# A change to a kernel

A Trainium2 kernel in raw Bass. Each change is traced through the code before it is run; then its result is given, and at the end why.

## The inputs

From the reference program:

~~~python
kernel_name = 'mk_macaron_d1_jaxref_r8_43d6f5'
~~~

The reference program's inputs, by name, type and shape:

~~~text
L0_attn_x: float32 [4, 1024, 256]
L0_attn_w_q: float32 [256, 256]
L0_attn_w_k: float32 [256, 256]
L0_attn_w_v: float32 [256, 256]
L0_attn_w_o: float32 [256, 256]
L0_attn_gate: float32 [1]
L0_attn_memories: float32 [4, 256, 256]
L0_attn_memory_norms: float32 [4, 256]
L0_ffn_w_gate: float32 [1024, 256]
L0_ffn_w_up: float32 [1024, 256]
L0_ffn_w_down: float32 [256, 1024]
~~~

## The kernel

This version passes the check below. Parts that the changes do not touch are left out, as marked.

~~~python
from contextlib import ExitStack
import concourse.bass as bass
from concourse import mybir
F32 = mybir.dt.float32
F32R = mybir.dt.float32r
BF16 = mybir.dt.bfloat16
ALU = mybir.AluOpType
ACT = mybir.ActivationFunctionType
AX = mybir.AxisListType
P = 128
B, S, D, F = 4, 1024, 256, 1024
HEADS, HD, MEM = 16, 16, 4
# ... lines 13 to 15 left out
CW = CT * P
CHUNKS = TILES // CT
DK = D // P
FK = F // P
# ... lines 20 to 33 left out
class Tally:
    def __init__(self, sem, credit=0, step=1):
        self.sem, self.credit, self.step = sem, credit, step
    def after(self, i):
        return (i + (self.credit + 1)) * self.step
    def give(self, eng):
        if self.credit:
            eng.sem_inc(self.sem, self.credit * self.step)
# ... lines 42 to 162 left out
    return sum(n is not None for steps in turn_list for _, _, n in steps)
# ... lines 164 to 173 left out
def build(nc, x, wg, wu, wd, wq, wk, wv, wo, memT, norms, gate, out):
    ctx = ExitStack()
    with ctx:
        def sem(name):
            return ctx.enter_context(nc.semaphore(name))
# ... lines 179 to 190 left out
        r_dram = nc.dram_tensor("o_sums", [B, HEADS, S], F32, kind="Internal").ap()
        o_dram = nc.dram_tensor("o_groups", [B, GROUPS, GH, 2, HD, S], F32, kind="Internal").ap()
        X = sb("X", [P, TILES, D])
        wgs, wus = pair("wg", [P, DK, F]), pair("wu", [P, DK, F])
        wds = pair("wd", [P, FK, D])
        wos = pair("wo", [P, DK, D])
        ident = sb("ident", [P, P])
        ident_b = sb("ident_b", [P, P], BF16)
        ones_b = sb("ones_b", [P, GH * S // P], BF16)
        mean_w = sb("mean_w", [P, P])
        xT = pair("xT", [P, DK, CW])
        xn = sb("xn", [P, CT, D])
        ln_sb = {tag: (sb("stats" + tag, [P, CT, 6]), sb("mv" + tag, [P, CT, 2]),
                       sb("veps" + tag, [P, CT]), sb("rstd" + tag, [P, CT])) for tag in ("_f", "_p")}
        neg_half = sb("neg_half", [P, CT])
        gate_sb = sb("gate_sb", [P, 1])
        gate_e = sb("gate_e", [P, 1])
        gate_d = sb("gate_d", [P, 1])
        g_mem = sb("g_mem", [P, 1])
        g_loc = sb("g_loc", [P, 1])
        with ExitStack() as att:
            mwo = pair("mwo", [P, DK, MEM * D], att)
            wqs, wks, wvs = (pair(n, [P, DK, D], att) for n in ("wq", "wk", "wv"))
            with ExitStack() as r:
                wqkvo_raw = sb("wqkvo_raw", [P, 4, DK, D], F32, r)
                memT_raw = sb("memT_raw", [P, MEM, DK, D], F32, r)
                wd_raw = sb("wd_raw", [P, FK, D], F32, r)
                with ExitStack() as r2:
                    wg_raw, wu_raw = sb("wg_raw", [P, DK, F], F32, r2), sb("wu_raw", [P, DK, F], F32, r2)
                memTs = pair("memTs", [P, MEM, DK, D], r)
            sig = pair("sig", [P, DK, S], att)
            xTp = pair("xTp", [P, DK, CW], att)
            elu = sb("elu", [P, DK, CW], F32, att)
            rest = sb("rest", [P, 2, CW], F32, att)
            part = [sb(f"part_{n}", [P, 2, CW], BF16, att) for n in "hml"]
            va = sb("va", [P, VA, HEADS, VW], F32, att)
            nrm = pair("nrm", [P, DK, MEM], att)
            nrm_raw = sb("nrm_raw", [P, DK, MEM], F32, att)
            rawT_sb = elu[0:MEM, 0, :]
            sums = sb("sums", [MEM, 2], F32, att)
            total = sb("total", [MEM, 1], F32, att)
            sums_d = sb("sums_d", [MEM, MEM], F32, att)
            rawc = sb("rawc", [P, BT, MEM], F32, att)
            rinv = sb("rinv", [P, BT, MEM], F32, att)
            rel = sb("rel", [P, MEM], F32, att)
            rmax = sb("rmax", [P, 1], F32, att)
            rexp = sb("rexp", [P, MEM], F32, att)
            rsum = sb("rsum", [P, 1], F32, att)
            rnorm = sb("rnorm", [P, 1], F32, att)
            wmem = sb("wmem", [P, MEM], F32, att)
            coef = sb("coef", [P, BT, MEM], F32, att)
            silu = sb("silu", [P, 2, CW], F32, att)
            gT = pair("gT", [P, FK, CW], att)
        with ExitStack() as r:
            Q, K, Vg = ([None] * GROUPS for _ in range(3))
            def slot(g):
                Q[g] = sb(f"Q{g}", [P, 2, GH, CW], BF16, r)
                K[g] = sb(f"K{g}", [P, GH, S], BF16, r)
                Vg[g] = sb(f"Vg{g}", [P, BT, GH * VW], F32, r)
            for g in (2, 3):
                slot(g)
            Osb = sb("Osb", [P, 2, CW], F32, r)
            den = sb("den", [P, HEADS * S // P], F32, r)
            with ExitStack() as f2:
                oT = pair("oT", [P, DK, CW], f2)
                o_in = sb("o_in", [P, 2, DK, CW], F32, f2)
                gated2 = sb("gated2", [P, 2, CW], F32, f2)
            slot(1)
            PT = sb("PT", [P, 2 * GH, CW], F32, r)
            slot(0)
            mask = sb("mask", [P, GH, P], BF16, r)
            mask_f = sb("mask_f", [P, P], F32, r)
            part_mx = sb("part_mx", [P, 2, 2 * MX, SLOTS], F32, r)
            rmx = sb("rmx", [P, 2, 2 * MX], F32, r)
            mx_rest = sb("mx_rest", [CT * GH, 2, P], F32, r)
            mx_part = [sb(f"mx_{n}", [CT * GH, 2, P], BF16, r) for n in "hml"]
        big = [ctx.enter_context(nc.psum_tensor(f"big{i}", [P, 2 * CW], F32)) for i in range(2)]
        bank = [ctx.enter_context(nc.psum_tensor(f"bank{i}", [P, CW], F32)) for i in range(4)]
        def half(i):
            return big[i // 2][:, (i % 2) * CW:(i % 2 + 1) * CW]
# ... lines 271 to 276 stand in the diff
        wd_hi, wd_lo = sem("wd_hi"), sem("wd_lo")
        class Ln:
            def __init__(self, tag, xT):
                self.xT = xT
                self.stats, self.mv, self.veps, self.rstd = ln_sb[tag]
                self.st_done, self.mv_done = sem("st_done" + tag), sem("mv_done" + tag)
                self.ve_done, self.rs_done = sem("ve_done" + tag), sem("rs_done" + tag)
                self.xn_done, self.xTr_done = sem("xn_done" + tag), sem("xTr_done" + tag)
                self.xh_done, self.xl_done = sem("xh_done" + tag), sem("xl_done" + tag)
        ln_f, ln_p = Ln("_f", xT), Ln("_p", xTp)
        class Ffn:
            def __init__(self, tag):
                self.second = tag == "2"
                self.g_ready, self.u_ready = Tally(sem("g_ready" + tag)), Tally(sem("u_ready" + tag))
                self.silu_done = Tally(sem("silu_done" + tag), 2)
                self.mul_done = Tally(sem("mul_done" + tag), 2)
                self.hi_done = Tally(sem("hi_done" + tag))
                self.lo_done = Tally(sem("lo_done" + tag), 2)
                self.gated = gated2 if self.second else silu
                self.d_ready = Tally(sem("d_ready" + tag), 1)
                self.x_done = Tally(sem("x_done" + tag), 2)
                if self.second:
                    self.o_in = Tally(sem("o_in_done"), 0, 16)
                    self.o_div = Tally(sem("o_div"))
                    self.oh, self.ol = Tally(sem("oh")), Tally(sem("ol"))
                    self.stored = sem("out_stored")
            def down_at(self, c):
                return c * (2 * CT) + (CT if is_last(c) else 2 * CT)
            def proj_at(self, c):
                return 0 if first(c) else c * (2 * CT) - CT
        ffn1, ffn2 = Ffn("1"), Ffn("2")
        sp_hi, sp_lo, mwo_ready = sem("sp_hi"), sem("sp_lo"), Tally(sem("mwo_ready"))
        mwo_hi, mwo_lo = sem("mwo_hi"), Tally(sem("mwo_lo"), 2)
        gate_step = sem("gate_step")
        va_ones = sem("va_ones")
        qk_ready = Tally(sem("qk_ready"))
        ph_done, rest_done = Tally(sem("ph_done")), Tally(sem("rest_done"), 4)
        pm_done, pl_done = Tally(sem("pm_done")), Tally(sem("pl_done"), 4)
        part_out = [Tally(sem(f"part_out{o}"), 1, 48) for o in range(2)]
        min_done, qe_done = Tally(sem("min_done")), Tally(sem("qe_done"))
        sf_done, sh_done, sl_done = Tally(sem("sf_done"), 2), Tally(sem("sh_done")), Tally(sem("sl_done"), 2)
        v_ready, v_free = Tally(sem("v_ready")), Tally(sem("v_free"))
        va_out = [Tally(sem(f"va_out{t}"), 1, 16) for t in range(CT)]
        raw_ready, raw_step = Tally(sem("raw_ready")), sem("raw_step")
        rawT_done, raw_turned = Tally(sem("rawT_done")), Tally(sem("raw_turned"))
        rel_ready, rexp_done, rmax_done = Tally(sem("rel_ready")), Tally(sem("rexp_done")), Tally(sem("rmax_done"))
        am_ready, am_done = Tally(sem("am_ready")), Tally(sem("am_done"), 2)
        am_step = sem("am_step")
        stack_in = [Tally(sem(f"stack_in{g}"), 0, 16 * 19) for g in range(GROUPS)]
        k_ones = [sem(f"k_ones{g}") for g in range(GROUPS)]
        ones_ok, ones_out = sem("ones_ok"), sem("ones_out")
        s_ready, ring_free = Tally(sem("s_ready")), Tally(sem("ring_free"))
        slots_ok, mx_done = sem("slots_ok"), Tally(sem("mx_done"))
        st_ready, p_done = Tally(sem("st_ready")), Tally(sem("p_done"), 2)
        masked, pv_done = Tally(sem("masked")), Tally(sem("pv_done"), 2)
        mT_ready = Tally(sem("mT_ready"), 1)
        mh_done = Tally(sem("mh_done"))
        mm_done, ml_done = Tally(sem("mm_done")), Tally(sem("ml_done"))
        mrow_in = [Tally(sem(f"mrow_in{i}"), 1, 16 * 3) for i in range(2)]
        o_out = Tally(sem("o_out"), 1)
        O_out = [Tally(sem(f"O_out{qc}"), 1, 16) for qc in range(2)]
        def apart(eng):
            eng.nop(nofuse=True)
        def dve_stats(dve, ln, n, chunk):
            if not first(n):
                dve.wait_ge(ln.mv_done, n * CT)
                dve.wait_ge(ln.ve_done, n)
                apart(dve)
            for t in range(CT):
                if first(n) and t % 2 == 0:
                    dve.wait_ge(x0_in[t // 2], 16)
                dve.bn_stats(ln.stats[:, t, :], X[:, chunk * CT + t, :]).then_inc(ln.st_done, 1)
            for t in range(CT):
                dve.wait_ge(ln.st_done, n * CT + (t + 1))
                apart(dve)
                dve.bn_aggr(ln.mv[:, t, :], ln.stats[:, t, :]).then_inc(ln.mv_done, 1)
        def pool_rstd(pool, ln, n):
            pool.wait_ge(ln.mv_done, n * CT + CT)
            if not first(n):
                pool.wait_ge(ln.rs_done, n)
# ... lines 357 to 362 left out
        def dve_norm(dve, ln, n, chunk):
# ... lines 364 to 366 left out
            for t in range(CT):
                dve.tensor_scalar(xn[:, t, :], X[:, chunk * CT + t, :], ln.mv[:, t, 0:1], ln.rstd[:, t:t + 1],
                                  ALU.subtract, ALU.mult).then_inc(ln.xn_done, 1)
# ... lines 370 to 386 left out
        def pe_first_up(pe):
            for w, dst, ready, free in ((wgs, half(0), ffn1.g_ready, ffn1.silu_done),
                                        (wus, half(2), ffn1.u_ready, ffn1.mul_done)):
# ... lines 390 to 398 left out
        def dve_xT(dve, ln, n, at):
            for k in range(DK):
                dve.wait_ge(ln.xh_done, n * DK + (k + 1))
                dve.tensor_tensor(ln.xT[1][:, k, :], at[k][:, :], ln.xT[0][:, k, :].bitcast(F32),
                                  ALU.subtract).then_inc(ln.xl_done, 1)
# ... lines 404 to 414 left out
        def pe_up(pe, f, c, j):
            i = c * FK + j
# ... lines 417 to 422 left out
        def pe_ffn_up(pe, f, c, more):
            for j in range(1 if first(c) else 0, FK):
                pe_up(pe, f, c, j)
        def pe_down(pe, f, c, t, dst):
            for j in range(FK):
                if t == 0:
                    pe.wait_ge(f.lo_done.sem, f.lo_done.after(c * FK + j))
                for n, (a, b) in enumerate(((0, 0), (0, 1), (1, 0))):
                    last = pe.matmul(dst, gT[a][:, j, t * P:(t + 1) * P], wds[b][:, j, :],
                                     start=j == 0 and n == 0, stop=j == FK - 1 and n == 2)
# ... lines 433 to 453 left out
        def act_silu(act, f, c, j):
            i = c * FK + j
            act.wait_ge(f.g_ready.sem, f.g_ready.after(i))
            free = f.mul_done if f.second else f.lo_done
            act.wait_ge(free.sem, free.after(i - 2))
            act.activation(silu[:, j % 2, :], up_bank(f, c, j)[0], ACT.Silu).then_inc(f.silu_done.sem, 1)
        def act_hi(act, f, c, j):
            act.wait_ge(f.mul_done.sem, f.mul_done.after(c * FK + j))
            if j == 0:
                act.wait_ge(f.d_ready.sem, f.d_ready.after(c * 2 * CT + (CT - 1) if f.second else c * CT - 1))
            act.activation(gT[0][:, j, :], f.gated[:, j % 2, :], ACT.Copy).then_inc(f.hi_done.sem, 1)
        def act_ffn(act, f, c, n_next):
            for j in range(FK):
# ... lines 467 to 471 left out
            act_hi(act, f, c, FK - 1)
# ... lines 473 to 486 left out
        def dve_proj_lo(dve, f, c):
            for k in range(DK):
                dve.wait_ge(f.oh.sem, f.oh.after(c * DK + k))
                dve.tensor_tensor(oT[1][:, k, :], o_in[:, 0, k, :], oT[0][:, k, :].bitcast(F32),
                                  ALU.subtract).then_inc(f.ol.sem, 1)
# ... lines 492 to 496 left out
        def dve_mul(dve, f, c, j):
            i = c * FK + j
            dve.wait_ge(f.silu_done.sem, f.silu_done.after(i))
            dve.wait_ge(f.u_ready.sem, f.u_ready.after(i))
            dve.wait_ge(f.lo_done.sem, f.lo_done.after(i - 2))
            dve.tensor_tensor(f.gated[:, j % 2, :], silu[:, j % 2, :], up_bank(f, c, j)[1],
                              ALU.mult).then_inc(f.mul_done.sem, 1)
        def dve_ffn(dve, f, c, n_next, next_chunk):
            for j in range(FK):
# ... lines 506 to 529 left out
        def pool_lo(pool, f, c, j):
            pool.wait_ge(f.hi_done.sem, f.hi_done.after(c * FK + j))
            pool.tensor_tensor(gT[1][:, j, :], f.gated[:, j % 2, :], gT[0][:, j, :].bitcast(F32),
                               ALU.subtract).then_inc(f.lo_done.sem, 1)
        def pool_ffn(pool, f, c, n_next):
            for j in range(FK):
                pool_lo(pool, f, c, j)
# ... lines 537 to 575 left out
        def _(sp):
# ... lines 577 to 648 left out
            sp.wait_ge(ffn1.d_ready.sem, ffn1.d_ready.after(CHUNKS * CT - 1))
# ... lines 650 to 682 left out
                             ).then_inc(r_out.sem, 16)
            def store_o(G, qc):
                sp.wait_ge(o_out.sem, o_out.after(2 * G + qc))
                sp.dma_start(o_dram[G // GROUPS, G % GROUPS, :, :, :, qc * CW:(qc + 1) * CW].rearrange(
                    "h r e q -> (h r e) q"), Osb[:, qc, :]).then_inc(O_out[qc].sem, 16)
            def core_turn(b, last=False):
                plan = turns(last)
                for g in range(GROUPS):
                    G = b * GROUPS + g
                    if G:
                        store_o(G - 1, 1)
                    if not (last and g > 0):
                        if not first(G):
                            sp.wait_ge(pv_done.sem, pv_done.after(G * NQ - 1))
                        load(*after_groups(b, g, 3))
                    if not (last and g == GROUPS - 1):
                        max_rows(sp, *after_groups(b, g, 1), 0)
                    if last and g == 2:
                        load_o(0, 0)
                    if b and g == 0:
                        load_sums(b - 1)
                    elif b and g == 1:
                        store_sums(b - 1)
                    store_o(G, 0)
                    if not (last and g == GROUPS - 1):
                        max_rows(sp, *after_groups(b, g, 1), 1)
                    else:
                        sp.wait_ge(ffn2.ol.sem, ffn2.ol.after(DK - 1))
                        load_o(0, 1)
            sp.wait_ge(am_done.sem, am_done.after(2 * B * BT - 1))
            load(0, 2)
            ones_rows(2)
            ones_rows(3)
            for b in range(B):
                core_turn(b, b == B - 1)
            store_o(B * GROUPS - 1, 1)
            load_sums(B - 1)
            def ffn2_pair(b, last=False):
                for cc in range(2):
                    c = b * 2 + cc
                    if not last:
                        sp.wait_ge(ffn2.ol.sem, ffn2.ol.after((c + 1) * DK + (DK - 1)))
                        load_o(b + 1, cc)
                    if c == 1:
                        store_sums(B - 1)
                    n = 1 if c == LAST else CT
                    for t in range(0, CT, n):
                        tiles = slice(c * CT + t, c * CT + t + n)
                        sp.wait_ge(ffn2.x_done.sem, ffn2.x_done.after(ffn2.down_at(c) + t + n - 1))
                        sp.dma_start(out_v[:, tiles, :], X[:, tiles, :]).then_inc(ffn2.stored, 16)
            for b in range(B):
                ffn2_pair(b, b == B - 1)
            sp.wait_ge(ffn2.stored, 16 * (CHUNKS - 1 + CT))
        @block.gpsimd
        def _(pool):
            pool.memset(neg_half[:, :], -0.5).then_inc(consts, 1)
            pool.memset(ident[:, :], 0.0).then_inc(ident_ok, 1)
            pool.memset(mean_w[:, :], 1.0 / S).then_inc(consts, 1)
            pool.memset(ones_b[:, :], 1.0).then_inc(ones_ok, 1)
            pool.wait_ge(ident_ok, 1)
            pool.affine_select(out=ident[:, :], in_=ident[:, :], compare_op=ALU.not_equal, fill=1.0, base=0,
                               pattern=[[-1, P]], channel_multiplier=1).then_inc(consts, 1)
            pool.wait_ge(consts, 3)
            pool.tensor_copy(ident_b[:, :], ident[:, :]).then_inc(consts, 1)
            pool_rstd(pool, ln_f, 0)
            for t in (ffn1.lo_done, ffn2.lo_done, pl_done, sl_done):
                t.give(pool)
            def part_lo(k, o):
                pool.wait_ge(pm_done.sem, pm_done.after(k * 4 + o))
                pool.wait_ge(part_out[o % 2].sem, part_out[o % 2].after(k * 2 + o // 2 - 1))
                apart(pool)
                pool.tensor_tensor(part[2][:, o % 2, :], rest[:, o % 2, :], part[1][:, o % 2, :],
                                   ALU.subtract).then_inc(pl_done.sem, 1)
            def sig_lo(k, o):
                cols = slice(k % 2 * CW, (k % 2 + 1) * CW)
                pool.wait_ge(sh_done.sem, sh_done.after(k * DK + o))
                pool.tensor_tensor(sig[1][:, o, cols], elu[:, o, :], sig[0][:, o, cols].bitcast(F32),
                                   ALU.subtract).then_inc(sl_done.sem, 1)
            for c in range(CHUNKS):
                k = c - 1
# ... lines 763 to 769 stand in the diff
                    if k >= 0 and j == 4:
                        part_lo(k, 0)
                        part_lo(k, 1)
                        sig_lo(k, 0)
                        sig_lo(k, 1)
                    if j == 2 and c < LAST:
                        pool_rstd(pool, ln_f, c + 1)
                if k >= 0:
                    part_lo(k, 2)
                    part_lo(k, 3)
            pool_rstd(pool, ln_p, LAST)
            pool.wait_ge(ln_p.rs_done, CHUNKS)
            pool.wait_ge(ffn1.d_ready.sem, ffn1.d_ready.after(CHUNKS * CT - 1))
            pool.memset(mask[:, :, :], 0.0).then_inc(mask_ok, 1)
            pool.memset(mask_f[:, :], 0.0).then_inc(mask_f_ok, 1)
            pool.wait_ge(mask_ok, 1)
            pool.affine_select(out=mask[:, :, :], in_=mask[:, :, :], compare_op=ALU.is_ge, fill=MASKED, base=0,
                               pattern=[[0, GH], [-1, P]], channel_multiplier=1).then_inc(mask_ok, 1)
            pool.wait_ge(mask_f_ok, 1)
            pool.affine_select(out=mask_f[:, :], in_=mask_f[:, :], compare_op=ALU.is_ge, fill=MASKED, base=0,
                               pattern=[[-1, P]], channel_multiplier=1).then_inc(mask_f_ok, 1)
            pool.wait_ge(mask_ok, 2)
            part_lo(LAST, 0)
            part_lo(LAST, 1)
            sig_lo(LAST, 0)
            sig_lo(LAST, 1)
            part_lo(LAST, 2)
            part_lo(LAST, 3)
            def core_maxrows(b, g, i, done):
                m = 2 * (b * GROUPS + g) + i
                pool.wait_ge(ring_free.sem, done)
                pool.wait_ge(mrow_in[i].sem, mrow_in[i].after(b * GROUPS + (g - 1)))
                apart(pool)
                pool.tensor_copy(mx_part[1][:, i, :], mx_rest[:, i, :]).then_inc(mm_done.sem, 1)
                pool.wait_ge(mm_done.sem, mm_done.after(m))
                pool.tensor_tensor(mx_part[2][:, i, :], mx_rest[:, i, :], mx_part[1][:, i, :],
                                   ALU.subtract).then_inc(ml_done.sem, 1)
            def causal(G, i, pair):
                if QUADS[i % NQ][3]:
                    pool.wait_ge(p_done.sem, p_done.after((G * NQ + i) * 2 + pair))
                    h0 = (i % 2) * GH + 2 * pair
                    diag = PT[:, h0:h0 + 2, 0:P]
                    apart(pool)
                    pool.affine_select(out=diag, in_=diag, compare_op=ALU.is_ge, fill=0.0, base=0,
                                       pattern=[[0, 2], [1, P]], channel_multiplier=-1).then_inc(masked.sem, 1)
            def core_turn(b, last=False):
                plan = turns(last)
                for g in range(GROUPS):
                    G = b * GROUPS + g
                    for step, a, n in plan[g]:
                        if step == "scores2":
                            causal(G, *a)
                        elif step == "maxrows":
                            core_maxrows(*after_groups(b, g, a[0]), a[1], ring_done(b, n))
                        elif step == "begin" and a[0] == 2:
                            pool_rstd(pool, ln_f, CHUNKS)
            for step, a, n in START:
                if step == "maxrows":
                    core_maxrows(0, *a, ring_done(0, n))
            causal(0, 0, 0)
            causal(0, 0, 1)
            for b in range(B):
                core_turn(b, b == B - 1)
            for c in range(CHUNKS - 1):
                pool_ffn(pool, ffn2, c, c + (CHUNKS + 1))
            pool_ffn(pool, ffn2, CHUNKS - 1, None)
        @block.scalar
        def _(act):
            for t in (ffn1.silu_done, ffn2.silu_done):
                t.give(act)
            act.preload_act_table(ACT.Silu)
            def up_part(i):
                cols = slice(i * UW, (i + 1) * UW)
                for n, dst, src in (("wg", wgs, wg_raw), ("wu", wus, wu_raw)):
                    act.wait_ge(up_in[n][i], 16)
                    act.activation(dst[0][:, :, cols], src[:, :, cols], ACT.Copy).then_inc(up_hi, 1)
            def weights(j):
                if j < UP - 1:
                    up_part(j + 1)
                if j == 3:
                    act.wait_ge(w_in["wd"], 16)
                    for i in range(2):
                        rows = slice(i * FK // 2, (i + 1) * FK // 2)
# ... lines 853 to 920 left out
            for c in range(CHUNKS):
                k = c - 1
                for j in range(FK):
                    act_silu(act, ffn1, c, j)
                    if j:
                        act_hi(act, ffn1, c, j - 1)
# ... lines 927 to 941 left out
                act_hi(act, ffn1, c, FK - 1)
# ... lines 943 to 996 left out
        def _(dve):
            for f in (ffn1, ffn2):
                f.mul_done.give(dve)
                f.x_done.give(dve)
            def up_part(i):
                cols = slice(i * UW, (i + 1) * UW)
                for n, (w, raw) in enumerate(((wgs, wg_raw), (wus, wu_raw))):
                    dve.wait_ge(up_hi, 2 * i + n + 1)
                    dve.tensor_tensor(w[1][:, :, cols], raw[:, :, cols], w[0][:, :, cols].bitcast(F32),
                                      ALU.subtract).then_inc(up_lo, 1)
            def weights(j):
                if j < UP - 1:
                    up_part(j + 1)
                if j == 3:
                    for i in range(2):
                        rows = slice(i * FK // 2, (i + 1) * FK // 2)
                        dve.wait_ge(wd_hi, i + 1)
                        dve.tensor_tensor(wds[1][:, rows, :], wd_raw[:, rows, :], wds[0][:, rows, :].bitcast(F32),
                                          ALU.subtract).then_inc(wd_lo, 1)
            def late_weights(t):
                if t < 2:
                    m = slice(t * MEM // 2, (t + 1) * MEM // 2)
                    dve.wait_ge(sp_hi, 2)
                    dve.tensor_tensor(memTs[1][:, m, :, :], memT_raw[:, m, :, :], memTs[0][:, m, :, :].bitcast(F32),
                                      ALU.subtract).then_inc(sp_lo, 1)
                if t == 1:
                    dve.tensor_tensor(wos[1][:, :, :], wqkvo_raw[:, 3, :, :], wos[0][:, :, :].bitcast(F32),
                                      ALU.subtract).then_inc(sp_lo, 1)
                for i in ((), (), (0, 1), (2,))[t]:
                    w = (wqs, wks, wvs)[i]
                    dve.wait_ge(sp_hi, 3 + i)
                    dve.tensor_tensor(w[1][:, :, :], wqkvo_raw[:, i, :, :], w[0][:, :, :].bitcast(F32),
                                      ALU.subtract).then_inc(sp_lo, 1)
                if t == 3:
                    dve.wait_ge(sp_hi, 6)
                    dve.tensor_tensor(nrm[1][:, :, :], nrm_raw[:, :, :], nrm[0][:, :, :].bitcast(F32),
                                      ALU.subtract).then_inc(sp_lo, 1)
            def memories_wo(j):
                for i in (2 * j, 2 * j + 1):
                    dve.wait_ge(mwo_hi, i + 1)
                    at = (slice(None), i // MEM, slice((i % MEM) * D, (i % MEM + 1) * D))
                    dve.tensor_tensor(mwo[1][at], main_bank[i % 2][:, 0:D], mwo[0][at].bitcast(F32),
                                      ALU.subtract).then_inc(mwo_lo.sem, 1)
# ... lines 1040 to 1049 left out
            def residual_stats(c, t):
                dve.wait_ge(ffn1.d_ready.sem, ffn1.d_ready.after(c * CT + t))
                tile = X[:, c * CT + t, :]
                dve.scalar_tensor_tensor(tile, down_bank(t), 0.5, tile, ALU.mult, ALU.add).then_inc(ffn1.x_done.sem, 1)
# ... lines 1054 to 1056 left out
                dve.wait_ge(ffn1.x_done.sem, ffn1.x_done.after(c * CT + t))
# ... lines 1058 to 1064 left out
            def low(k, o):
                dve.wait_ge(ph_done.sem, ph_done.after(k * 4 + o))
                dve.wait_ge(pl_done.sem, pl_done.after(k * 4 + (o - 2)))
                dve.tensor_tensor(rest[:, o % 2, :], qk_bank(k, o), part[0][:, o % 2, :],
                                  ALU.subtract).then_inc(rest_done.sem, 1)
# ... lines 1070 to 1083 left out
                q_elu(k, 0)
                q_elu(k, 1)
            def raw_clip(k):
                at = RAW * (k // 2)
                dve.wait_ge(raw_turned.sem, raw_turned.after(k))
                dve.tensor_scalar(rawc[:, k % 2 * CT:(k % 2 + 1) * CT, :],
                                  turned_bank(k)[:, 0:CT * MEM].rearrange("p (t m) -> p t m", m=MEM),
                                  MEM_EPS, None, ALU.max).then_inc(raw_step, 1)
                if k % 2:
                    dve.wait_ge(raw_step, at + 4)
                    dve.reciprocal(rinv[:, :, :], rawc[:, :, :]).then_inc(raw_step, 1)
            def raw_sums(k):
                at = RAW * (k // 2)
                dve.wait_ge(rawT_done.sem, rawT_done.after(k))
                dve.tensor_tensor(total[:, :], sums[:, 0:1], sums[:, 1:2], ALU.add).then_inc(raw_step, 1)
                dve.wait_ge(raw_step, at + 2)
                apart(dve)
                dve.tensor_scalar(sums_d[:, :], ident[0:MEM, 0:MEM], total[:, 0:1], None,
                                  ALU.mult).then_inc(raw_step, 1)
            def relevance(b):
                dve.wait_ge(rel_ready.sem, rel_ready.after(b))
                dve.tensor_copy(rel[:, :], rel_bank(2 * b + 1)[:, 0:MEM]).then_inc(raw_step, 1)
                dve.wait_ge(raw_step, b * RAW + 6)
                dve.tensor_reduce(rmax[:, :], rel[:, :], AX.X, ALU.max, negate=True).then_inc(rmax_done.sem, 1)
            def memory_weights(b):
                dve.wait_ge(rexp_done.sem, rexp_done.after(b))
                dve.reciprocal(rnorm[:, :], rsum[:, :]).then_inc(raw_step, 1)
                dve.wait_ge(raw_step, b * RAW + 7)
                dve.tensor_scalar(wmem[:, :], rexp[:, :], rnorm[:, 0:1], g_mem[:, 0:1], ALU.mult,
                                  ALU.mult).then_inc(raw_step, 1)
                dve.wait_ge(raw_step, b * RAW + 8)
                dve.tensor_tensor(coef[:, :, :], rinv[:, :, :], wmem[:, :].unsqueeze(1).broadcast_to([P, BT, MEM]),
                                  ALU.mult).then_inc(raw_step, 1)
                dve.wait_ge(raw_step, b * RAW + 9)
            def memory_add(b, t):
                at = mem_bank(b, t)
                for m in range(MEM):
                    if m % 2 == 0:
                        dve.wait_ge(am_ready.sem, am_ready.after((b * BT + t) * 2 + m // 2))
                    tile = X[:, b * BT + t, :]
                    last = dve.scalar_tensor_tensor(tile, at[m // 2][:, m % 2 * D:(m % 2 + 1) * D],
                                                    coef[:, t, m:m + 1], tile, ALU.mult, ALU.add)
                    if m % 2:
                        last.then_inc(am_done.sem, 1)
                        if m < MEM - 1:
                            dve.wait_ge(am_done.sem, am_done.after((b * BT + t) * 2))
                    else:
                        last.then_inc(am_step, 1)
                        dve.wait_ge(am_step, (b * BT + t) * 2 + (m // 2 + 1))
            dve_stats(dve, ln_f, 0, 0)
            dve_norm(dve, ln_f, 0, 0)
            up_part(0)
            dve_xT(dve, ln_f, 0, bank)
            for c in range(CHUNKS):
                k = c - 1
                for j in range(FK):
                    dve_mul(dve, ffn1, c, j)
                    if c == 0:
                        weights(j)
                    if k == 0 and j == 0:
                        gates()
                    if k >= 0 and j == 0:
                        if k % 2 == 0 and k:
                            memory_weights(k // 2 - 1)
                        project_norm(k)
                    if k >= 0 and j == 3:
                        dve_xT(dve, ln_p, k, xT_bank(k))
                    if c >= 3 and j < CT:
                        memory_add((c - 3) // 2, (c - 3) % 2 * CT + j)
                    if k >= 0 and j == 4:
                        queries(k)
                    if k == 0 and j < CT:
                        memories_wo(j)
                    if j == 2 and c < LAST:
                        dve.wait_ge(*(x1_in, 16) if c == 0 else (xr_in, 16 * (CHUNKS - 2)))
                        dve_stats(dve, ln_f, c + 1, c + 1)
                    if j == 5 and c < LAST:
                        if k >= 0:
                            dve.wait_ge(ln_p.xTr_done, (k + 1) * DK)
                        dve_norm(dve, ln_f, c + 1, c + 1)
# ... lines 1164 to 1169 stand in the diff
                    if k >= 0 and k % 2 and t == 1:
                        raw_sums(k)
                    residual_stats(c, t)
                    if c == 0:
                        late_weights(t)
                    if k >= 0 and t == 1:
                        raw_clip(k)
                    if k >= 0 and k % 2 and t == 2:
                        relevance(k // 2)
            def row_max(b, g, u, n, done):
                G = b * GROUPS + g
                qt, h, nh, _, _, slot = UNITS[u]
                s = ring_at[ring_bank(n)][:, :].rearrange("p (h k) -> p h k", h=nh)
                col = qt // CT * MX + h * CT + qt % CT
                dve.wait_ge(s_ready.sem, s_ready.after(G * NU + u))
                if masked_by_dve(G, u):
                    for j in range(GH):
                        last = dve.tensor_tensor_reduce(s[:, j, :], s[:, j, :], mask_f[:, :], 1.0, -3.0e38,
                                                        ALU.add, ALU.max,
                                                        part_mx[:, g % 2, col + j * CT:col + j * CT + 1, slot])
                    last.then_inc(ring_free.sem, 1)
                else:
                    dve.tensor_reduce(part_mx[:, g % 2, col:col + (nh - 1) * CT + 1:CT, slot], s, AX.X,
                                      ALU.max).then_inc(ring_free.sem, 1)
                if u in (NU0 - 1, NU - 1):
                    i = int(u == NU - 1)
                    dve.wait_ge(ring_free.sem, done)
                    if not first(G) and not first(G - 1):
                        dve.wait_ge(mT_ready.sem, mT_ready.after(2 * (G - 2) + i))
                    cols = slice(i * MX, (i + 1) * MX)
                    dve.tensor_reduce(rmx[:, g % 2, cols], part_mx[:, g % 2, cols, :], AX.X,
                                      ALU.max).then_inc(mx_done.sem, 1)
            def core_maxrows(b, g, i, n):
                m = 2 * (b * GROUPS + g) + i
                s = ring_at[ring_bank(n)][0:MX, 0:P]
                dve.wait_ge(mrow_in[i].sem, mrow_in[i].after(b * GROUPS + (g - 1)))
                dve.wait_ge(mT_ready.sem, mT_ready.after(m))
                apart(dve)
                dve.tensor_scalar(mx_part[0][:, i, :], s, -1.0, None, ALU.mult).then_inc(mh_done.sem, 1)
                dve.wait_ge(mh_done.sem, mh_done.after(m))
                dve.scalar_tensor_tensor(mx_rest[:, i, :], s, -1.0, mx_part[0][:, i, :], ALU.mult,
                                         ALU.subtract).then_inc(ring_free.sem, 1)
            def core_turn(b, last=False):
                plan = turns(last)
                for g in range(GROUPS):
                    if b and g == 1:
                        dve_sums(dve, b - 1)
                    for step, a, n in plan[g]:
                        if step == "scores1":
                            row_max(*after_groups(b, g, a[0]), a[1], n, ring_done(b, n))
                        elif step == "maxrows":
                            core_maxrows(*after_groups(b, g, a[0]), a[1], n)
                        elif step == "begin":
                            if a[0] == 0:
                                dve_proj_div(dve, ffn2, 0)
                                dve_proj_lo(dve, ffn2, 0)
                            elif a[0] == 1:
                                dve_residual(dve, ffn2, 0, 0, 1.0)
                                dve.wait_ge(ffn2.x_done.sem, ffn2.x_done.after(CT - 1))
                                dve_stats(dve, ln_f, CHUNKS, 0)
                                dve_norm(dve, ln_f, CHUNKS, 0)
                            elif a[0] == 3:
                                dve_xT(dve, ln_f, CHUNKS, bank)
            def start(steps):
                for step, a, n in steps:
                    if step == "scores1":
                        row_max(0, *a, n, ring_done(0, n))
                    else:
                        core_maxrows(0, *a, n)
            dve.wait_ge(ffn1.d_ready.sem, ffn1.d_ready.after(CHUNKS * CT - 1))
            dve.memset(part_mx[:, :, :, :], -3.0e38).then_inc(slots_ok, 1)
            dve.wait_ge(slots_ok, 1)
            project_norm(LAST)
            memory_add(B - 2, CT)
            memory_add(B - 2, CT + 1)
            dve_xT(dve, ln_p, LAST, xT_bank(LAST))
            memory_add(B - 2, CT + 2)
            queries(LAST)
            start(START[:EARLY])
            memory_add(B - 2, CT + 3)
# ... lines 1250 to 1269 left out
        def _(pe):
            pe.wait_ge(consts, 4)
            for f in (ffn1, ffn2):
                f.d_ready.give(pe)
            def weights(j):
                if j % (FK // UP) == 0:
                    pe.wait_ge(up_lo, 2 * (j // (FK // UP)) + 2)
# ... lines 1277 to 1327 left out
            for c in range(CHUNKS):
# ... lines 1329 to 1332 left out
                for j in range(FK):
# ... lines 1334 to 1337 left out
                    else:
                        pe_up(pe, ffn1, c, j)
                    if j == 0 and k > 0:
                        pe.wait_ge(raw_step, ((k - 1) // 2) * RAW + (6 if k % 2 == 0 else 1))
                    if j == 1 and c:
                        pe.wait_ge(ffn1.x_done.sem, ffn1.x_done.after(c * CT - 1))
# ... lines 1344 to 1382 left out
                for t in range(CT):
                    if t >= 2:
                        pe.wait_ge(ffn1.x_done.sem, ffn1.x_done.after(c * CT + t - 2))
# ... lines 1386 to 1388 left out
                    pe_down(pe, ffn1, c, t, down_bank(t))
# ... lines 1390 to 1395 left out
            def tail(start):
                pe.wait_ge(ffn1.silu_done.sem, ffn1.silu_done.after(CHUNKS * FK - 1))
                pe.wait_ge(ffn1.mul_done.sem, ffn1.mul_done.after(CHUNKS * FK - 1))
# ... lines 1399 to 1556 left out
~~~

## The check

Each version is built for the chip and then run in the instruction-level simulator with its race detector on. The run must end, and the outputs must be finite and agree with the reference within bounds. A version can fail by a data race, a semaphore race, a deadlock, NaN or inf, wrong values, a read of memory that it has not written, or a refusal by the build. The simulator fills memory that was never written with NaN and refuses most reads of bytes that still belong to an earlier tile.

## Change 1, to the kernel above

~~~diff
--- before.py
+++ after.py
@@ -271,6 +271,7 @@
         x0_in, x1_in, xr_in = [sem(f"x0_in{i}") for i in range(2)], sem("x1_in"), sem("xr_in")
         w_in = {n: sem(f"{n}_in") for n in ("wd", "wqkvo", "memT", "small")}
         up_in = {n: [sem(f"{n}{i}_in") for i in range(UP)] for n in ("wg", "wu")}
+        last_lo = sem("last_lo")
         consts, ident_ok, mask_ok = sem("consts"), sem("ident_ok"), sem("mask_ok")
         mask_f_ok = sem("mask_f_ok")
         up_hi, up_lo = sem("up_hi"), sem("up_lo")
@@ -763,7 +764,12 @@
                 if k >= 0:
                     pool_rstd(pool, ln_p, k)
                 for j in range(FK):
-                    pool_lo(pool, ffn1, c, j)
+                    if j < FK - 1:
+                        pool_lo(pool, ffn1, c, j)
+                    else:
+                        pool.wait_ge(ffn1.lo_done.sem, ffn1.lo_done.after(c * FK + FK - 2))
+                        pool.wait_ge(last_lo, c + 1)
+                        pool.sem_inc(ffn1.lo_done.sem, 1)
                     if k == 0 and j == 4:
                         pool.wait_ge(mwo_ready.sem, mwo_ready.after(DK * MEM - 1))
                         pool.memset(va[:, :, :, HD:VW], 1.0).then_inc(va_ones, 1)
@@ -1164,6 +1170,9 @@
                     if k >= 0 and j == 6:
                         low(k, 2)
                         low(k, 3)
+                dve.wait_ge(ffn1.hi_done.sem, ffn1.hi_done.after(c * FK + FK - 1))
+                dve.tensor_tensor(gT[1][:, FK - 1, :], ffn1.gated[:, (FK - 1) % 2, :], gT[0][:, FK - 1, :].bitcast(F32),
+                                  ALU.subtract).then_inc(last_lo, 1)
                 if c < LAST:
                     dve_xT(dve, ln_f, c + 1, main_bank[0:2])
                 for t in range(CT):
~~~

### Trace

1. Hunks in order.
 - Hunk 1 adds one semaphore, `last_lo`.
 - Hunk 2 (Pool, FFN1 chunk loop): for j = FK-1 = 7 the `pool_lo` becomes a wait on `lo_done`, a wait on `last_lo` and `pool.sem_inc(ffn1.lo_done.sem, 1)`.
 - Hunk 3 (DVE): after the j loop, a wait on `hi_done`, then a `tensor_tensor` reading `ffn1.gated[:, 1, :]` (`silu`) and `gT[0][:, 7, :]`, writing `gT[1][:, 7, :]`, incrementing `last_lo`.

2. Values. F = 1024 and P = 128, so FK = 8. `lo_done` has credit 2, step 1: `after(i)` = i + 3. On Pool at c = 0 the wait is `after(6)` = 9, and Pool has given 2 + 7 = 9. At c = 3 it is `after(30)` = 33 = 2 + 31; at c = 7, `after(62)` = 65 = 2 + 63. The `sem_inc` then makes 10, 34 and 66, what the removed instruction gave. `last_lo` reaches c + 1 with one increment per chunk. `hi_done` has no credit: DVE waits for 8, 32, 64, and ACT has made 8(c + 1) by then.

3. Can the `sem_inc` overtake an earlier Pool increment? The Trainium skill's PSUM page warns that a sequencer instruction does not wait for dispatched engine work to complete. Here `pool.wait_ge(ffn1.lo_done.sem, ffn1.lo_done.after(c * FK + FK - 2))` holds until the j = 6 subtraction has completed, so no engine increment of this semaphore is pending. The next one, `pool_lo(c + 1, 0)`, is issued after the `sem_inc`. Each `lo_done` value keeps one meaning.

4. Does `lo_done` still vouch for the DVE write? PE in `pe_down` at t = 0, j = 7 waits for `after(c * 8 + 7)`, met only by the `sem_inc`, which stands behind `pool.wait_ge(last_lo, c + 1)`. `last_lo` is attached to the producing subtraction, so it marks completion, not dispatch. The chain to PE is whole.

5. Are the new DVE inputs ready? `gated` is `silu` for ffn1, and slot 1 was rewritten by `dve_mul(c, 7)` on DVE itself. Queue order alone does not make that visible. ACT's `act_hi` waits for `mul_done` and then increments `hi_done`; DVE waits for that, covering both the product and `gT[0][:, 7, :]`.

6. Who overwrites those bytes next? `act_silu(c + 1, 1)` has i = 8c + 9 and waits for `lo_done.after(8c + 7)`: the new increment, after the DVE read. `dve_mul(c + 1, 1)` waits likewise. ACT's next `gT[0]` writes begin behind `d_ready.after(c * CT - 1)` for the previous chunk.

7. WAR on `gT[1][:, 7, :]`: PE reads it in chunk c - 1. `act_hi(c, 0)` waits for that chunk's last `d_ready`, and `hi_done` for j = 7 comes later. DVE's own `residual_stats` waited for it too. Closed.

8. Does the earlier DVE wait make a cycle? DVE now needs `hi_done(c, 7)` before `dve_xT(c + 1)`. The product for j = 7 is already issued. `residual_stats` already depended on `hi_done(c, 7)` through Pool and PE, so only `dve_xT` moved behind it. Its increment is `xl_done`; printed ACT code does not wait on it. ACT lines 927 to 941 are left out, so that order is not read directly.

9. Pool is held by `last_lo` before `part_lo(k, 2)` and `(k, 3)`. Could DVE need these first? `low(k, 2)` and `low(k, 3)` wait for `pl_done` of (k, 0) and (k, 1), which Pool issued at j = 4. Pool's `pool_rstd` for c + 1 runs at j = 2, before `dve_norm` at j = 5. No cycle.

10. At c = LAST, `dve_xT` is skipped and `last_lo` = 8 frees Pool for its tail. `part_mx` and the masks are written after `d_ready` of the last tile, hence after PE read `gT`. FFN2 keeps `pool_ffn`.

11. Legality: the operands are those of the old Pool instruction, all SBUF and starting at one partition. `dve_xT` uses the same `bitcast(F32)` subtract into a pair's low part. The printed semaphores come to roughly 130 of 256 on the core, of which some are reserved, with a few unseen.

12. No fault found. The riskiest new access is the DVE read of `silu[:, 1, :]` against ACT's next overwrite, closed by `pool.wait_ge(last_lo, c + 1)` ahead of the `sem_inc`. The remaining doubt is ACT's unseen order. The forecast is a pass.

Verdict before the run: it passes the check (chance of passing: 90 in 100).

### Result

The version passed the check. It also gave the right result on a Trainium2 chip.

## Why change 1 passed

A near version failed with a semaphore race:

~~~text
SemaphoreRace: Pool (I-1345) increments semaphore 146:lo_done1 from 9 to 10 and is not ordered after PE (I-9072)'s wait for it >= 9, which can be met by Pool (I-1343) (incremented it to 9) and also by this update: on hardware the wait may pass after either.
~~~

From that version to this one:

~~~diff
--- before.py
+++ after.py
@@ -768,4 +768,5 @@
                         pool_lo(pool, ffn1, c, j)
                     else:
+                        pool.wait_ge(ffn1.lo_done.sem, ffn1.lo_done.after(c * FK + FK - 2))
                         pool.wait_ge(last_lo, c + 1)
                         pool.sem_inc(ffn1.lo_done.sem, 1)
~~~

The easiest place to break is the bare `pool.sem_inc(ffn1.lo_done.sem, 1)`. A semaphore carries a count, not the name of its setter. The `sem_inc` is a sequencer update; the Trainium skill's PSUM page says such an update waits only for dispatch of earlier engine work, not its completion. `last_lo` does not help: its chain runs through `hi_done` for j = 7 and the DVE subtraction, not through Pool's subtraction for j = 6.

At c = 0 the credit of 2 plus seven subtractions makes 9, the value PE awaits in `pe_down` for j = 6. In the near version the `sem_inc` could supply that 9 while the j = 6 write of `gT[1][:, 6, :]` was still running. The message says this: PE's wait for >= 9 can be met by I-1343 and also by I-1345. I-1343 is likely the j = 6 subtraction and I-1345 the `sem_inc`.

`pool.wait_ge(ffn1.lo_done.sem, ffn1.lo_done.after(c * FK + FK - 2))` keeps it right. It waits for 9, so only the subtraction can make 9 and the `sem_inc` always makes 10. `pool.wait_ge(last_lo, c + 1)` in turn makes 10 mean that DVE's write is done.

The deciding rule comes from the message, with the reason in that skill page.

The trace in hindsight. Step 3 decided it: it asked whether the `sem_inc` can overtake an earlier Pool increment and closed that with the `lo_done` wait, the one line the near version lacks. Step 2's values hold on recount: 9, 33 and 65 before the update, 10, 34 and 66 after it. Step 8 rested partly on left-out ACT lines 927 to 941, and step 11's "roughly 130 of 256" semaphores was an estimate. The pass settles that there is no deadlock and that the build accepts the kernel; it does not confirm that count. Step 12 named the `silu` read as riskiest, while the near version's failure points to the `sem_inc`, already closed in step 3.

To carry over. When a compute instruction's increment is replaced by a bare `sem_inc` on the same semaphore, check that the queue first waits for its own previous engine increment to land, or that the bare update is ordered after every wait which that increment is meant to meet; otherwise the bare update can satisfy a wait meant for the unfinished one.
